# A change to a kernel

A Trainium2 kernel in raw Bass. Each change is traced through the code before it is run; then its result is given, and at the end why.

## The inputs

From the reference program:

~~~python
kernel_name = 'mk_decoder_postln_d2_seqx_r4_fa11b4'
~~~

The reference program's inputs, by name, type and shape:

~~~text
x: float32 [16, 256, 256]
ctx_512: float32 [16, 120, 128]
L0_attn_splat_centers: float32 [16, 16, 16]
L0_attn_splat_deltas: float32 [16, 16, 16]
L0_attn_splat_log_scales: float32 [16, 16]
L0_attn_splat_log_amplitudes: float32 [16, 16]
L0_attn_movement_scale: float32 []
L0_attn_temperature: float32 []
L0_attn_qkv_w: float32 [768, 256]
L0_attn_out_w: float32 [256, 256]
L0_xattn_Wq: float32 [256, 256]
L0_xattn_Wkv: float32 [512, 128]
L0_xattn_Wo: float32 [256, 256]
L0_ffn_router_w: float32 [256, 8]
L0_ffn_router_b: float32 [8]
L0_ffn_expert_w: float32 [8, 256, 256]
L0_ffn_expert_b: float32 [8, 256]
L1_attn_w_qkv: float32 [256, 768]
L1_attn_b_qkv: float32 [768]
L1_attn_w_out: float32 [256, 256]
L1_attn_b_out: float32 [256]
L1_xattn_ln1_g: float32 [256]
L1_xattn_ln1_b: float32 [256]
L1_xattn_ln2_g: float32 [256]
L1_xattn_ln2_b: float32 [256]
L1_xattn_a1_wq: float32 [16, 256, 32]
L1_xattn_a1_wk: float32 [16, 256, 32]
L1_xattn_a1_wv: float32 [16, 256, 32]
L1_xattn_a1_li1_w: float32 [512, 256]
L1_xattn_a1_li1_b: float32 [256]
L1_xattn_a1_lnx_g: float32 [256]
L1_xattn_a1_lnx_b: float32 [256]
L1_xattn_a1_lny_g: float32 [256]
L1_xattn_a1_lny_b: float32 [256]
L1_xattn_a1_ln3_g: float32 [256]
L1_xattn_a1_ln3_b: float32 [256]
L1_xattn_a1_li2_w: float32 [256, 1024]
L1_xattn_a1_li2_b: float32 [1024]
L1_xattn_a1_li3_w: float32 [1024, 256]
L1_xattn_a1_li3_b: float32 [256]
L1_xattn_a2_wq: float32 [16, 256, 32]
L1_xattn_a2_wk: float32 [16, 128, 32]
L1_xattn_a2_wv: float32 [16, 128, 32]
L1_xattn_a2_li1_w: float32 [512, 256]
L1_xattn_a2_li1_b: float32 [256]
L1_xattn_a2_lnx_g: float32 [256]
L1_xattn_a2_lnx_b: float32 [256]
L1_xattn_a2_lny_g: float32 [128]
L1_xattn_a2_lny_b: float32 [128]
L1_xattn_a2_ln3_g: float32 [256]
L1_xattn_a2_ln3_b: float32 [256]
L1_xattn_a2_li2_w: float32 [256, 1024]
L1_xattn_a2_li2_b: float32 [1024]
L1_xattn_a2_li3_w: float32 [1024, 256]
L1_xattn_a2_li3_b: float32 [256]
L1_ffn_expert_sel: float32 [16, 256]
L1_ffn_keys: float32 [16, 256, 64]
L1_ffn_values: float32 [16, 64, 256]
L1_ffn_route_scale: float32 [1]
~~~

## The kernel

This version passes the check below. Parts that the changes do not touch are left out, as marked.

~~~python
from contextlib import ExitStack
import concourse.bass as bass
from concourse import mybir
F32 = mybir.dt.float32
F16 = mybir.dt.float16
BF16 = mybir.dt.bfloat16
ALU = mybir.AluOpType
ACT = mybir.ActivationFunctionType
AX = mybir.AxisListType
P = 128
BATCH, TOK, DM, CTX_TOK, CTX_DIM = 16, 256, 256, 120, 128
LANES = 3
SETS = 2
HEADS = 16
NT = TOK // P
KT = DM // P
EPS = 1e-5
# ... lines 18 to 29 left out
PAIR = 2
# ... lines 31 to 45 left out
ATTNS = [
# ... lines 47 to 53 left out
class Counts:
    def __init__(self):
        self.increments, self.awaited = {}, {}
    def one(self, sem):
        self.increments[sem.num] = self.increments.get(sem.num, 0) + 1
        return 1
    def sent(self, sem):
        return self.increments.get(sem.num, 0)
    def upcoming(self, engine, sem, n=1):
        key = (str(engine.engine), sem.num)
        self.awaited[key] = self.awaited.get(key, 0) + n
        return self.awaited[key]
    def bank_of(self, engine, full):
        return (self.awaited[(str(engine.engine), full.num)] - 1) % RING
# ... lines 68 to 73 left out
def phase_order():
    phases, at, started = [], {}, 0
    for lane in LANE_ORDER:
        k, b = at.get(lane, (len(ATTNS), None))
        if k == len(ATTNS):
            k, b, started = 0, started, started + 1
        phases.append((k, b, lane))
        at[lane] = k + 1, b
    return phases
LANE = {b: lane for _, b, lane in phase_order()}
PHASES = [(k, b) for k, b, _ in phase_order()]
PHASE = {kb: p for p, kb in enumerate(PHASES)}
NEXT = {b: min((n for n in LANE if n > b and LANE[n] == LANE[b]), default=None) for b in LANE}
ORDER = [(k, b, h) for k, b in PHASES for h in heads_of(ATTNS[k])]
STEPS = len(ORDER) + PV_LAG
TAIL = len(ATTNS)
def low_on_pool(g):
    return g % PAIR == 1 and not ATTNS[ORDER[g][0]].keep_after
def ends_group(a, h):
    return h % a.group == a.group - 1 or h == HEADS - 1
CHAINS = [(k, b) for k in range(TAIL + 1) for b in range(BATCH)]
TURNS = 4
# ... lines 96 to 113 stand in the diff
        for stage, at in EARLY[k]:
            yield stage, first * TURNS_OF_PHASE + at
    last = PHASE[k, b] - 1 if k < TAIL else first + 1
    late = LATE_SOON[k] if k > 0 and last == first else LATE.get(k, LATE_OTHER)
    for stage, at in late:
# ... lines 119 to 138 stand in the diff
def decoder(nc, io, out):
    with ExitStack() as ctx:
        def sb(name, shape, dt=F32):
            return ctx.enter_context(nc.sbuf_tensor(name, shape, dt))
        def semaphore(name):
            return ctx.enter_context(nc.semaphore(name))
# ... lines 145 to 185 left out
        parity = sb("parity", [P, 2])
        zero_one = sb("zero_one", [P, 33], F16)
        inv_var = sb("inv_var", [P, KT])
# ... lines 189 to 196 stand in the diff
        xa = [sb(f"xa{s}", [P, NT, DM]) for s in range(LANES)]
        z = [sb(f"z{s}", [P, NT, DM]) for s in range(2)]
        cx = [sb(f"cx{s}", [P, CTX_DIM]) for s in range(LANES)]
        cxT = [t[:, 0:CTX_TOK] for t in cx]
        qT = [pair(f"q{s}", 4, TOK) for s in range(SETS)]
        kT = [pair(f"k{s}", 4, TOK) for s in range(SETS)]
        val = [pair(f"v{s}", NT * HEADS, 33) for s in range(SETS)]
        oT = pair("oT", 4, TOK)
# ... lines 205 to 210 stand in the diff
        hidT = pair("hidT", 4, TOK)
        xT, yT, xoT = inT[:, :, 0:KT, :], inT[:, :, KT:2 * KT, :], oT[:, :, 0:KT, :]
        xs = o_tok[:, :, 0:DM]
# ... lines 214 to 223 stand in the diff
        mr = sb("mr", [P, NT, 24])
        nmax = sb("nmax", [P, NT])
        esum = sb("esum", [P, NT])
# ... lines 227 to 234 left out
        bank = [ctx.enter_context(nc.psum_tensor(f"bank{i}", [P, 512], F32)) for i in range(8)]
# ... lines 236 to 245 left out
        c_in = [semaphore(f"c{s}_in") for s in range(LANES)]
# ... lines 247 to 252 left out
        z_ready = [semaphore(f"z_ready{s}") for s in range(LANES)]
        zo_ready = semaphore("zo_ready")
        zc_ready = semaphore("zc_ready")
        var_ready = semaphore("var_ready")
        rstd_ready = semaphore("rstd_ready")
# ... lines 258 to 261 left out
        dve_step = semaphore("dve_step")
        out_ready = semaphore("out_ready")
        out_done = [semaphore(f"out{s}_done") for s in range(2)]
        counts = Counts()
        one, sent, upcoming, bank_of = counts.one, counts.sent, counts.upcoming, counts.bank_of
        def load(e, i, dst, src):
            e.dma_start(dst, src).then_inc(w_ready[i], 16)
# ... lines 269 to 278 left out
        def add_weight(w, src, first=0):
# ... lines 280 to 282 left out
            for t in range(0, tiles, step_t):
                nt = min(step_t, tiles - t)
# ... lines 285 to 300 left out
        with nc.Block() as block:
            @block.sync
            def _(e):
# ... lines 304 to 331 left out
            def _(e):
# ... lines 333 to 373 left out
            def _(e):
# ... lines 375 to 382 left out
            def _(e):
# ... lines 384 to 429 left out
        with nc.Block() as block:
            freed, ready, raw_order, low_banks, high = {}, {}, [], [], {}
# ... lines 432 to 440 left out
            def loads_of(b):
                return sum(LANE[n] == LANE[b] for n in range(b + 1))
# ... lines 443 to 445 left out
            def _(e):
# ... lines 447 to 567 left out
                def exact_scores(pair):
                    k, b, _ = ORDER[pair[0]]
# ... lines 570 to 603 left out
                def weighted_values(g):
                    k, b, h = ORDER[g]
                    a, s = ATTNS[k], PHASE[k, b] % SETS
                    D = a.dim
# ... lines 608 to 613 left out
                    if a.keep_after:
                        e.wait_ge(pm_ready, upcoming(e, pm_ready))
# ... lines 616 to 645 left out
                def gates_transposed(chosen, k, b):
                    ps = slot("a", "gmT", k, b)
                    stream(ps, STREAM_GATES)
                    e.wait_ge(chosen, upcoming(e, chosen))
# ... lines 650 to 655 left out
                def gain_rows(i):
                    ps = slot("v", "gain")
                    for part in range(2):
                        last = mm(ps[:, :], ident_h[GROW:GROW + 2, GROW + i:GROW + i + 1].broadcast_to([2, P]),
                                  g_rows[:, part, :], start=part == 0, stop=part == 1)
                    last.then_inc(v_full, one(v_full))
                def hidden_layer(w1, w2, name, k, b, xT, hidT, bias=None, gates=None, low=None):
                    for part in range(2):
                        feature_major(w1, part * 4 * P, 4, xT, KT, TOK, name + str(part), k, b,
# ... lines 665 to 668 left out
                        if gates is not None:
                            for m in range(part * 4, part * 4 + 4, 2):
                                ps = slot("v", "mix")
                                for i in range(2):
                                    for p_ in range(2):
                                        last = mm(ps[:, i * TOK:(i + 1) * TOK], gates[:, m + i, :], gmT[:, p_, :],
                                                  start=p_ == 0, stop=p_ == 1)
                                last.then_inc(v_full, one(v_full))
                        if part == 0:
                            yield
                    yield
                    token_major(w2, 0, DM, hidT, 4, token_tiles, "v", k0=4,
                                halves=[(name + "1", k, b, m) for m in (0, 2)])
                    if k == 4:
                        gain_rows(1)
                    yield
                def between_attentions(k, b):
                    s = LANE[b]
                    if k > 0:
                        a = ATTNS[k - 1]
                        heads_done = o_done, groups_before(k - 1, b)
                        by = "act" if a.causal else "dve"
                        if a.causal:
                            to_raw("oT", k, b)
                        for f in range(0, a.tiles, 2):
                            transposes(o_tok, 2, "oT", k, b, first=f, by=by,
                                       after=heads_done if f == 0 else None, meanwhile=STREAM_HEADS)
                        yield
                        e.wait_ge(*has_high("oT", k, b))
                        w_out = (w_o0, w_o1, w_o2, w_li1[0], w_li1[1])[k - 1]
                        token_major(w_out, 0, DM, oT, a.tiles, token_tiles, "v",
                                    bias=(None, None, 0, 1, 2)[k - 1], low=("oT", k, b))
                        yield
                        if k == 3:
                            gain_rows(0)
                            yield
                            yield
                    if k == 2:
                        to_xT(x[s], z_ready[s], "xT_e", k, b)
                        yield
                        e.wait_ge(*has_high("xT_e", k, b))
                        token_major(w_router, 0, EXPERTS, xoT, KT, token_tiles, "v", low=("xT_e", k, b))
                        yield
                        gates_transposed(best_ready, k, b)
                        for n in range(EXPERTS):
                            if n in (1, 4):
                                yield
                            if n == 1:
                                e.wait_ge(*moved("gmT", k, b))
                                ps = slot("v")
                                for t in range(NT):
                                    last = product(ps[:, t * DM:(t + 1) * DM],
                                                   lambda gp, _: gmT[0:EXPERTS, gp, t * P:t * P + P],
                                                   lambda bp, _: b_exp[:, bp, :], 1)
                                last.then_inc(v_full, one(v_full))
                            token_major(w_exp, 0, DM, xoT, KT, token_tiles, "v", k0=n * KT)
                        yield
                    if k >= 4:
                        i = k - 4
                        to_xT(z[z_of(k, b)], zo_ready, "xoT", k, b, by="act")
                        yield
                        e.wait_ge(*has_high("xoT", k, b))
                        yield from hidden_layer(w_li2[i], w_li3[i], "hidden", k, b, xoT, hidT, bias=3 + i,
                                                low=("xoT", k, b))
                        if k == 4:
                            yield
                    if k == 5:
                        to_xT(z[z_of(k, b)], z_ready[s], "xT", k, b)
                        yield
                        e.wait_ge(*has_high("xT", k, b))
                        token_major(w_sel, 0, TOP_EXPERTS, tailT, KT, token_tiles, "a", "sel", k, b, low=("xT", k, b))
# ... lines 740 to 743 left out
                        yield from hidden_layer(w_keys, w_vals, "relu", k, b, tailT, hidT, gates=spread)
                        return
                    a = ATTNS[k]
                    if k == 0:
                        e.wait_ge(x_in[s], 16 * loads_of(b))
                        to_xT(x[s], None, "xT", k, b)
                    elif k < 3:
                        to_xT(x[s], z_ready[s], "xT", k, b)
                    else:
                        to_xT(z[z_of(k, b)], z_ready[s], "xT", k, b, by="act")
                    if k == 4:
                        e.wait_ge(zc_ready, upcoming(e, zc_ready))
                        ps = slot("a", "yT", k, b)
                        nc.tensor.transpose(ps[:, 0:CTX_TOK], cx[s][0:CTX_TOK, 0:CTX_DIM],
                                            ident[0:CTX_TOK, 0:CTX_TOK]).then_inc(a_full, one(a_full))
                    yield
                    e.wait_ge(*has_high("xT", k, b))
# ... lines 761 to 766 left out
                    for what, w, col, source, n, tok in (("q", w_q, col_q, xT, KT, TOK),
                                                         ("k", w_k, col_k, y, n_in, a.keys)):
                        if a.splat:
                            feature_major(w, col, a.tiles, source, n, tok, what + "_raw", k, b,
                                          low=("xT", k, b) if what == "q" else None)
# ... lines 772 to 774 left out
                            r0 = 4 * (raw_order.index((what + "_raw", k, b)) % 2)
                            ps = slot("a", what, k, b)
                            for t in range(KT):
                                o = ps[:, t * TOK:(t + 1) * TOK]
                                mm(o, minus2c[:, t], raw[:, r0 + t, :], start=True, stop=False)
                                last = mm(o, block16[:, :, :].rearrange("p a b -> p (a b)"),
                                          raw[:, r0 + KT + t, :], start=False, stop=True)
                            last.then_inc(a_full, one(a_full))
                        else:
                            direct = not a.causal and (a.dim == 32 or what == "q")
                            feature_major(w, col, a.tiles, source, n, tok, what, k, b,
                                          by="dve" if direct else "act", low=("xT", k, b) if what == "q" else None)
# ... lines 787 to 789 left out
                between = {(k, b): between_attentions(k, b) for k, b in CHAINS}
                for _ in between[FIRST_CHAIN]:
                    pass
# ... lines 793 to 807 stand in the diff
                moves = [0]
                def next_half():
                    n = moves[0]
# ... lines 811 to 814 left out
                def highs(*moves_of):
                    e.wait_ge(a_full, upcoming(e, a_full))
                    ps = ring_a[bank_of(e, a_full)]
                    for dst, src, scale in moves_of:
                        last = act(dst, src(ps), ACT.Copy, scale=scale)
                    last.then_inc(high_ready, one(high_ready))
                def to_features(ps, high, at, gain=None, offset=None):
                    src = ps[:, :].rearrange("p (t n) -> p t n", t=KT)
                    if offset is None:
                        act(high[:, 0], src, ACT.Copy)
                        return act(raw[:, at:at + KT, :], src, ACT.Copy)
                    for f in range(KT):
                        for dst in (high[:, 0, f, :], raw[:, at + f, :]):
                            last = act(dst, src[:, f, :], ACT.Identity, bias=offset[:, f:f + 1],
# ... lines 829 to 832 left out
                def next_features(xT, gain=None, offset=None):
# ... lines 834 to 837 left out
                    e.wait_ge(a_full, upcoming(e, a_full))
                    to_features(ring_a[bank_of(e, a_full)], xT, at, gain, offset).then_inc(a_done, one(a_done))
                def raw_tiles(tiles, n_tok, high=None, bias=None):
                    at = next_half()
                    for m in range(0, tiles, 2):
                        e.wait_ge(a_full, upcoming(e, a_full))
# ... lines 844 to 863 left out
                def exponentials(g):
                    a = ATTNS[ORDER[g][0]]
                    e.wait_ge(a_full, upcoming(e, a_full))
# ... lines 867 to 874 left out
                def hidden_layer(k, name, function, bias=None):
                    for part in range(2):
                        at = next_half()
                        for m in range(0, 4, 2):
                            e.wait_ge(a_full, upcoming(e, a_full))
# ... lines 880 to 891 left out
                def between_attentions(k, b):
                    s = PHASE[k, b] % SETS if k < TAIL else None
                    if k > 0:
                        a = ATTNS[k - 1]
                        if a.causal:
                            at = next_half()
                            e.wait_ge(a_full, upcoming(e, a_full))
                            ps = ring_a[bank_of(e, a_full)]
                            to_features(ps, oT, at, offset=bq2[:, 4:6]).then_inc(a_done, one(a_done))
# ... lines 901 to 908 left out
                    if k == 2:
                        next_features(xoT)
                        yield
                        e.wait_ge(nmax_ready, upcoming(e, nmax_ready))
# ... lines 913 to 917 left out
                        e.wait_ge(a_full, upcoming(e, a_full))
# ... lines 919 to 930 left out
                    if k == 5:
                        next_features(tailT)
                        yield
                        e.wait_ge(a_full, upcoming(e, a_full))
# ... lines 935 to 937 left out
                        e.wait_ge(a_full, upcoming(e, a_full))
# ... lines 939 to 946 left out
                    else:
                        i = k - 3
                        at = next_half()
                        e.wait_ge(a_full, upcoming(e, a_full))
# ... lines 951 to 955 left out
                        if i == 1:
                            e.wait_ge(a_full, upcoming(e, a_full))
# ... lines 958 to 963 left out
                    if a.splat:
                        for part in range(2):
# ... lines 966 to 968 left out
                            e.wait_ge(a_full, upcoming(e, a_full))
                            ps = ring_a[bank_of(e, a_full)]
                            for t in range(KT):
                                last = act(raw[:, at + t, :], ps[:, t * TOK:(t + 1) * TOK], ACT.Exp,
# ... lines 973 to 989 left out
                    value_tiles(a, s)
                    yield
                between = {(k, b): between_attentions(k, b) for k, b in CHAINS}
# ... lines 993 to 1023 stand in the diff
                def gain(s):
                    e.wait_ge(v_full, upcoming(e, v_full))
                    rows = ring_v[bank_of(e, v_full)][:, :].rearrange("p (c a n) -> p c a n", c=2, a=1)
                    for c, op, done in ((0, ALU.mult, dve_step), (1, ALU.add, v_done)):
                        v.scalar_tensor_tensor(xa[s][:, :, :], rows[:, c].broadcast_to([P, NT, DM]), 1 / W_SCALE,
                                               xa[s][:, :, :], ALU.mult, op).then_inc(done, one(done))
                        e.wait_ge(done, sent(done))
                def low_part(low, src, high):
                    return v.tensor_tensor(low, src, high, ALU.subtract)
                def split(src, high, low, scale=None):
                    if scale is None:
                        v.tensor_copy(high, src).then_inc(dve_step, one(dve_step))
                        e.wait_ge(dve_step, sent(dve_step))
                        return v.tensor_tensor(low, src, high, ALU.subtract)
                    v.tensor_scalar(high, src, scale, None, ALU.mult).then_inc(dve_step, one(dve_step))
                    e.wait_ge(dve_step, sent(dve_step))
# ... lines 1040 to 1048 left out
                def next_bank():
                    e.wait_ge(high_ready, upcoming(e, high_ready))
                    return ring_a[low_banks[(counts.awaited[(str(e.engine), high_ready.num)]) - 1]]
# ... lines 1052 to 1097 left out
                def row_maxima(g):
                    k, b, h = ORDER[g]
                    e.wait_ge(v_full, upcoming(e, v_full))
# ... lines 1101 to 1111 left out
                def normalise(g):
# ... lines 1113 to 1116 left out
                    if sent(o_done) > 0:
                        e.wait_ge(o_done, sent(o_done))
                    e.wait_ge(o_full, upcoming(e, o_full))
# ... lines 1120 to 1122 left out
                    e.wait_ge(dve_step, sent(dve_step))
                    dst = o_tok[:, :, first * D:(h + 1) * D].rearrange("p t (h d) -> p t h d", d=D)
# ... lines 1125 to 1127 left out
                def add_bank(dst, other, scale=1 / W_SCALE):
                    e.wait_ge(v_full, upcoming(e, v_full))
                    ps = ring_v[bank_of(e, v_full)][:, :].rearrange("p (t n) -> p t n", t=NT)
                    v.scalar_tensor_tensor(dst[:, :, :], ps, scale, other[:, :, :],
                                           ALU.mult, ALU.add).then_inc(v_done, one(v_done))
                    e.wait_ge(v_done, sent(v_done))
                def hidden_layer(name, k, b, hidT, dst, gated=False):
                    for part in range(2):
# ... lines 1136 to 1139 left out
                        for m in (0, 2):
                            e.wait_ge(*moved(name + str(part), k, b, m))
                            tiles = raw[:, at + m:at + m + 2, :]
                            if gated:
                                r = tiles.rearrange("p t n -> p (t n)")
                                e.wait_ge(v_full, upcoming(e, v_full))
                                v.tensor_tensor(r, ring_v[bank_of(e, v_full)][:, :], r, ALU.mult
                                                ).then_inc(v_done, one(v_done))
                                e.wait_ge(v_done, sent(v_done))
# ... lines 1149 to 1152 left out
                def choose_best():
                    e.wait_ge(v_full, upcoming(e, v_full))
                    v.scalar_tensor_tensor(
# ... lines 1156 to 1158 left out
                        ALU.mult, ALU.add).then_inc(v_done, one(v_done))
                    e.wait_ge(v_done, sent(v_done))
                    for t in range(NT):
                        v.max(top8[:, t], lg[:, t, 0:EXPERTS]).then_inc(dve_step, one(dve_step))
                    e.wait_ge(dve_step, sent(dve_step))
                    v.tensor_copy(lgv[:, :, 0:1], top8[:, :, 0:1]).then_inc(dve_step, one(dve_step))
                    v.tensor_scalar(nmax[:, :], top8[:, :, 0], -1.0, None, ALU.mult).then_inc(nmax_ready, one(nmax_ready))
                    e.wait_ge(dve_step, sent(dve_step))
                    for t in range(NT):
                        v.match_replace(mr[:, t, 0:16], lgv[:, t], lg[:, t], MARK).then_inc(dve_step, one(dve_step))
                    e.wait_ge(dve_step, sent(dve_step))
                    v.tensor_scalar(gm[:, :, 0:EXPERTS], mr[:, :, 0:EXPERTS], MARK, None, ALU.is_equal).then_inc(dve_step, one(dve_step))
                    e.wait_ge(exps_ready, upcoming(e, exps_ready))
                    v.reciprocal(gate[:, :], esum[:, :]).then_inc(dve_step, one(dve_step))
                    e.wait_ge(dve_step, sent(dve_step))
# ... lines 1174 to 1176 left out
                    e.wait_ge(dve_step, sent(dve_step))
# ... lines 1178 to 1180 left out
                    e.wait_ge(dve_step, sent(dve_step))
                def choose_four(k, b):
                    e.wait_ge(*moved("sel", k, b))
                    v.tensor_scalar(ex[:, :, :], ex[:, :, :], 1.0, None, ALU.add).then_inc(dve_step, one(dve_step))
                    e.wait_ge(dve_step, sent(dve_step))
                    v.reciprocal(pe16[:, :, 0:16], ex[:, :, :]).then_inc(dve_step, one(dve_step))
                    e.wait_ge(dve_step, sent(dve_step))
                    for t in range(NT):
                        v.max(top8[:, t], pe16[:, t, 0:16]).then_inc(dve_step, one(dve_step))
                    e.wait_ge(dve_step, sent(dve_step))
                    v.tensor_copy(pv[:, :, 0:TOP_K], top8[:, :, 0:TOP_K]).then_inc(dve_step, one(dve_step))
                    v.tensor_reduce(gate[:, :], top8[:, :, 0:TOP_K], AX.X, ALU.add).then_inc(dve_step, one(dve_step))
                    e.wait_ge(dve_step, sent(dve_step))
# ... lines 1194 to 1196 left out
                    e.wait_ge(dve_step, sent(dve_step))
                    v.reciprocal(gate[:, :], gate[:, :]).then_inc(dve_step, one(dve_step))
                    e.wait_ge(dve_step, sent(dve_step))
# ... lines 1200 to 1202 left out
                    e.wait_ge(dve_step, sent(dve_step))
# ... lines 1204 to 1206 left out
                    e.wait_ge(dve_step, sent(dve_step))
# ... lines 1208 to 1212 left out
                def between_attentions(k, b):
                    s = LANE[b]
                    zk = None if k < 3 else z[z_of(k, b)]
                    if k > 0:
                        a = ATTNS[k - 1]
                        if a.causal:
                            at = next_half("oT", k, b)
                            low_part(oT[:, 1, 0:a.tiles, :], raw[:, at:at + a.tiles, :], oT[:, 0, 0:a.tiles, :]
                                     ).then_inc(split_done, one(split_done))
                        else:
                            for f in range(0, a.tiles, 2):
                                lows(oT[:, 1, f:f + 2, :], oT[:, 0, f:f + 2, :])
# ... lines 1225 to 1245 stand in the diff
                        yield
                        choose_best()
                        yield
                        for n in range(EXPERTS):
# ... lines 1250 to 1253 left out
                            e.wait_ge(v_full, upcoming(e, v_full))
                            ps = ring_v[bank_of(e, v_full)]
                            for t in range(NT):
                                signal = dve_step if t < NT - 1 else v_done
                                v.scalar_tensor_tensor(x[s][:, t, :], ps[:, t * DM:(t + 1) * DM],
                                                       gmw[:, t, n:n + 1], x[s][:, t, :],
# ... lines 1260 to 1266 stand in the diff
                        low_part(xoT[:, 1], raw[:, at:at + KT, :], xoT[:, 0]).then_inc(split_done, one(split_done))
                        e.wait_ge(xa_ready, upcoming(e, xa_ready))
# ... lines 1269 to 1284 stand in the diff
                        yield
                        choose_four(k, b)
# ... lines 1287 to 1293 stand in the diff
                        return
                    a = ATTNS[k]
                    if k == 1:
# ... lines 1297 to 1306 stand in the diff
                        at = next_half("xT", k, b)
                        low_part(inT[:, 1], raw[:, at:at + 4, :], inT[:, 0]).then_inc(split_done, one(split_done))
                    else:
                        at = next_half("yT", k, b)
                        low_part(xT[:, 1], raw[:, at:at + KT, :], xT[:, 0]).then_inc(dve_step, one(dve_step))
                        low_part(yT[:, 1, 0, 0:CTX_TOK], raw[:, at + 2, 0:CTX_TOK], yT[:, 0, 0, 0:CTX_TOK]
                                 ).then_inc(split_done, one(split_done))
                    yield
                    for what in ("q", "k"):
                        if a.splat:
                            at = next_half(what + "_raw", k, b)
                            v.tensor_tensor(raw[:, at + KT:at + 2 * KT, :], raw[:, at:at + 2, :],
                                            raw[:, at:at + 2, :], ALU.mult).then_inc(split_done, one(split_done))
# ... lines 1320 to 1327 left out
                between = {(k, b): between_attentions(k, b) for k, b in CHAINS}
                for _ in between[FIRST_CHAIN]:
                    pass
                for n in range(0, STEPS, PAIR):
# ... lines 1332 to 1354 stand in the diff
                    e.wait_ge(*moved("p", m))
                    n = a.key_tiles[0][1]
                    cols = TOK * len(a.key_tiles) - (P if a.causal else 0)
# ... lines 1358 to 1369 left out
                def between_attentions(k, b):
                    s = LANE[b]
                    if k > 0:
# ... lines 1373 to 1379 stand in the diff
                        if k == 3:
                            root()
                            yield
                            root()
                            yield
                    if k == 2:
                        for step in ("xT_e", "router", "best", "experts"):
# ... lines 1387 to 1392 stand in the diff
                        root()
                        yield
                        if k == 4:
                            root()
                            yield
                    if k == 5:
                        for step in ("xT", "sel", "gates", "r0", "r1"):
                            yield
# ... lines 1401 to 1408 stand in the diff
                between = {(k, b): between_attentions(k, b) for k, b in CHAINS}
# ... lines 1410 to 1424 stand in the diff
                    e.dma_start(dst, src).then_inc(sem, 16)
                def rows_of(t, b):
                    return t[b].rearrange("(t p) f -> p t f", p=P)
# ... lines 1428 to 1431 left out
                def fetch_ctx_t(b, last=None):
                    if last is not None:
                        e.wait_ge(*moved("yT", 4, last))
                    fetch(cxT[LANE[b]], io["ctx_t"][b], c_in[LANE[b]])
                def fetch_ctx(b):
                    e.wait_ge(*was_split("xT", 1, b))
                    fetch(cx[LANE[b]][0:CTX_TOK, :], io["ctx"][b], c_in[LANE[b]])
                def send(b):
                    e.wait_ge(*moved("out", b))
                    s = z_of(TAIL, b)
# ... lines 1442 to 1445 left out
                    fetch_ctx_t(b)
                for (chain, stage), _ in sorted(PLACE.items(), key=lambda item: item[1]):
                    k, b = chain
# ... lines 1449 to 1455 stand in the diff
                    if (k, stage) == (4, "xT") and following is not None:
                        fetch_ctx_t(following, b)
                for s in range(2):
                    e.wait_ge(out_done[s], 16 * sum(z_of(TAIL, b) == s for b in range(BATCH)))
def laid_out(i):
# ... lines 1461 to 1466 left out
    d = {
        "x": np_("x"),
        "ctx": np_("ctx_512"),
# ... lines 1470 to 1525 left out
~~~

## The check

Each version is built for the chip and then run in the instruction-level simulator with its race detector on. The run must end, and the outputs must be finite and agree with the reference within bounds. A version can fail by a data race, a semaphore race, a deadlock, NaN or inf, wrong values, a read of memory that it has not written, or a refusal by the build. The simulator fills memory that was never written with NaN and refuses most reads of bytes that still belong to an earlier tile. The race detector takes semaphore waits and drains, with what follows from them, as order. Queue order serves between TensorE's matmuls and transposes, except in the row-tile case below; on another engine it does not order a compute instruction's write after an earlier compute instruction's read, whatever the distance. It also counts as data races, when nothing orders them, two engines on one PSUM bank and 32-partition quadrant, reads included; two matmuls from different row tiles of one tiling mode into one bank and quadrant; and two Pool instructions in which different Q7 cores both read or both write the same 16 partitions, the cores being counted from each operand's start partition. A wait on an engine's compute instruction covers its earlier compute instructions. Most reads of SBUF or PSUM bytes last written under another tensor's name are refused, padding included.

## Change 1, to the kernel above

~~~diff
--- before.py
+++ after.py
@@ -96,18 +96,23 @@
 TURNS_OF_PHASE = HEADS // PAIR * TURNS
 EARLY = {
     0: (),
-    1: (("oT", 7), ("out", 9)),
-    2: (("oT", 7), ("out", 9), ("xT_e", 12), ("router", 14), ("best", 18), ("experts", 21), ("experts2", 25)),
-    3: (("oT", 7), ("out", 9), ("norm2", 13), ("norm3", 17)),
-    4: (("oT", 7), ("out", 9), ("xoT", 12), ("h0", 14), ("h1", 17), ("h2", 20), ("norm3", 25)),
-    TAIL: (("oT", 7), ("out", 9), ("xoT", 12), ("h0", 14), ("h1", 17), ("h2", 20), ("xT", 25), ("sel", 28)),
+    1: (("oT", 9), ("out", 11), ("out2", 12)),
+    2: (("oT", 9), ("out", 11), ("out2", 12), ("xT_e", 15), ("router", 17), ("best", 21), ("experts", 23),
+        ("experts2", 27), ("experts3", 28)),
+    3: (("oT", 9), ("out", 11), ("norm2", 13), ("norm3", 16), ("norm4", 18)),
+    4: (("oT", 9), ("out", 11), ("out2", 12), ("ctx", 13), ("ctx2", 14), ("xoT", 15), ("h0", 17), ("h1", 20),
+        ("h2", 23), ("norm3", 25), ("norm4", 27)),
+    TAIL: (("oT", 9), ("out", 11), ("out2", 12), ("xoT", 15), ("h0", 17), ("h1", 20), ("h2", 23), ("h3", 24),
+           ("xT", 27), ("sel", 29)),
 }
 LATE = {
-    0: (("xT", 0), ("q_raw", 3), ("q", 6), ("k_raw", 11), ("k", 13), ("v", 19)),
-    TAIL: (("gates", 2), ("r0", 4), ("r1", 7), ("r2", 10)),
+    0: (("xT", 1), ("q_raw", 3), ("q", 7), ("k_raw", 11), ("k", 14), ("v", 19)),
+    TAIL: (("gates", 2), ("r0", 4), ("r1", 7), ("r2", 10), ("r3", 11)),
 }
 LATE_OTHER = (("xT", 3), ("q", 8), ("k", 13), ("v", 19))
-LATE_SOON = {1: (("xT", 14), ("q", 18), ("k", 22), ("v", 26)), 3: (("xT", 21), ("q", 24), ("k", 27), ("v", 29))}
+LATE_SOON = {1: (("xT", 16), ("q", 19), ("k", 23), ("v", 27)), 3: (("xT", 22), ("q", 25), ("k", 28), ("v", 30))}
+VECTOR_ONLY = ("out2", "experts3", "norm4", "h3", "r3", "ctx2")
+LAG = {"tensor": 0, "scalar": 0, "vector": 0, "gpsimd": 0}
 def places(k, b):
     if k > 0:
         first = PHASE[k - 1, b] + 1
@@ -119,20 +124,24 @@
         yield stage, last * TURNS_OF_PHASE + at
 PLACE = {(chain, stage): at for chain in CHAINS for stage, at in places(*chain)}
 FIRST_CHAIN = (0, PHASES[0][1])
-def timetable():
+def has_stage(engine, stage):
+    if stage in VECTOR_ONLY:
+        return engine == "vector"
+    return stage != "ctx" or engine in ("vector", "gpsimd")
+def timetable(engine):
     table = {}
-    for (chain, _), at in sorted(PLACE.items(), key=lambda item: (item[1], item[0][0][0])):
-        if chain != FIRST_CHAIN:
-            table.setdefault(at, []).append(chain)
+    for (chain, stage), at in sorted(PLACE.items(), key=lambda item: (item[1], item[0][0][0])):
+        if chain != FIRST_CHAIN and has_stage(engine, stage):
+            table.setdefault(at + LAG[engine], []).append(chain)
     return table
-TIMETABLE = timetable()
-def turn(between, n, m):
-    for chain in TIMETABLE.get(n // PAIR * TURNS + m, ()):
+TIMETABLE = {engine: timetable(engine) for engine in LAG}
+def turn(engine, between, n, m):
+    for chain in TIMETABLE[engine].get(n // PAIR * TURNS + m, ()):
         next(between[chain])
-def finish(between):
-    for at in sorted(TIMETABLE):
+def finish(engine, between):
+    for at in sorted(TIMETABLE[engine]):
         if at >= STEPS // PAIR * TURNS:
-            for chain in TIMETABLE[at]:
+            for chain in TIMETABLE[engine][at]:
                 next(between[chain])
 def z_of(k, b):
     return (PHASE[k - 1, b] + 1) % 2
@@ -189,8 +198,6 @@
         w_bias = sb("w_bias", [P, KT])
         k_scale = sb("k_scale", [P, 2, KT])
         s_small = sb("s_small", [P, 16])
-        cen = sb("cen", [P, 2, KT, 16])
-        dlt = sb("dlt", [P, 2, KT, 16])
         minus_half = sb("minus_half", [P, NT])
         p_log = sb("p_log", [P, 1])
         x = [sb(f"x{s}", [P, NT, DM]) for s in range(LANES)]
@@ -205,6 +212,7 @@
         inT = pair("inT", 4, TOK)
         tailT = pair("tailT", KT, TOK)
         raw = sb("raw", [P, 8, TOK])
+        cen, dlt = (raw[:, i, 0:4 * 16].rearrange("p (o t s) -> p o t s", o=2, t=KT) for i in range(2))
         o_tok = sb("o_tok", [P, NT, 512])
         p32 = sb("p32", [P, PBUF32, NT * TOK])
         prob = sb("prob", [P, 2, PBUF, NT * TOK], F16)
@@ -214,10 +222,10 @@
         probm = sb("probm", [P, 2, MBUF, NT, P], F16)
         negm = sb("negm", [P, HEADS * NT], F16)
         recip = sb("recip", [P, NT, HEADS // 2])
-        stats = sb("stats", [P, NT, 6])
-        mv = sb("mv", [P, NT, 2])
-        veps = sb("veps", [P, NT])
-        rstd = sb("rstd", [P, NT])
+        stats = [sb(f"stats{i}", [P, NT, 6]) for i in range(2)]
+        mv = [sb(f"mv{i}", [P, NT, 2]) for i in range(2)]
+        veps = [sb(f"veps{i}", [P, NT]) for i in range(2)]
+        rstd = [sb(f"rstd{i}", [P, NT]) for i in range(2)]
         lg = sb("lg", [P, NT, 16])
         lgv = sb("lgv", [P, NT, 8])
         top8 = sb("top8", [P, NT, 8])
@@ -793,15 +801,15 @@
                 for n in range(0, STEPS, PAIR):
                     if n < len(ORDER):
                         row_scores((n, n + 1))
-                    turn(between, n, 0)
+                    turn("tensor", between, n, 0)
                     if 0 <= n - EXACT_LAG < len(ORDER):
                         exact_scores((n - EXACT_LAG, n - EXACT_LAG + 1))
-                    turn(between, n, 1)
+                    turn("tensor", between, n, 1)
                     for i in range(PAIR):
                         if n >= PV_LAG:
                             weighted_values(n - PV_LAG + i)
-                        turn(between, n, 2 + i)
-                finish(between)
+                        turn("tensor", between, n, 2 + i)
+                finish("tensor", between)
             @block.scalar
             def _(e):
                 act = nc.scalar.activation
@@ -993,31 +1001,38 @@
                 for _ in between[FIRST_CHAIN]:
                     pass
                 for n in range(0, STEPS, PAIR):
-                    turn(between, n, 0)
+                    turn("scalar", between, n, 0)
                     for g in (n - EXACT_LAG, n - EXACT_LAG + 1):
                         if 0 <= g < len(ORDER):
                             exponentials(g)
                     for m in range(1, TURNS):
-                        turn(between, n, m)
-                finish(between)
+                        turn("scalar", between, n, m)
+                finish("scalar", between)
             @block.vector
             def _(e):
                 v = nc.vector
                 moves = [0]
                 def flat(t):
                     return t[:, :, :].rearrange("p t f -> p (t f)")
-                def norm(src, dst, ready=dve_step, n=P, nt=NT):
+                norms = [0]
+                def norm_begin(src, n=P, nt=NT):
+                    i = norms[0] % 2
+                    norms[0] += 1
                     for t in range(nt):
-                        v.bn_stats(stats[0:n, t], src[0:n, t, :]).then_inc(dve_step, one(dve_step))
+                        v.bn_stats(stats[i][0:n, t], src[0:n, t, :]).then_inc(dve_step, one(dve_step))
                     e.wait_ge(dve_step, sent(dve_step))
                     for t in range(nt):
-                        v.bn_aggr(mv[0:n, t], stats[0:n, t]).then_inc(dve_step, one(dve_step))
-                    e.wait_ge(dve_step, sent(dve_step))
-                    v.tensor_scalar(veps[0:n, 0:nt], mv[0:n, 0:nt, 1], EPS, None, ALU.add).then_inc(var_ready, one(var_ready))
-                    e.wait_ge(rstd_ready, upcoming(e, rstd_ready))
+                        v.bn_aggr(mv[i][0:n, t], stats[i][0:n, t]).then_inc(dve_step, one(dve_step))
+                    e.wait_ge(dve_step, sent(dve_step))
+                    v.tensor_scalar(veps[i][0:n, 0:nt], mv[i][0:n, 0:nt, 1], EPS, None, ALU.add
+                                    ).then_inc(var_ready, one(var_ready))
+                    return norms[0]
+                def norm_end(number, src, dst, ready=dve_step, n=P, nt=NT):
+                    i = (number - 1) % 2
+                    e.wait_ge(rstd_ready, number)
                     for t in range(nt):
                         signal = dve_step if t < nt - 1 else ready
-                        v.tensor_scalar(dst[0:n, t, :], src[0:n, t, :], mv[0:n, t, 0:1], rstd[0:n, t:t + 1],
+                        v.tensor_scalar(dst[0:n, t, :], src[0:n, t, :], mv[i][0:n, t, 0:1], rstd[i][0:n, t:t + 1],
                                         ALU.subtract, ALU.mult).then_inc(signal, one(signal))
                     e.wait_ge(dve_step, sent(dve_step))
                     e.wait_ge(ready, sent(ready))
@@ -1225,21 +1240,29 @@
                         yield
                         if k <= 2:
                             add_bank(x[s], x[s])
-                            norm(x[s], x[s], z_ready[s])
+                            number = norm_begin(x[s])
+                            yield
+                            norm_end(number, x[s], x[s], z_ready[s])
                         elif k == 3:
                             add_bank(x[s], x[s])
-                            norm(x[s], x[s])
+                            number = norm_begin(x[s])
                         else:
                             wait_sent(k, b)
                             add_bank(xs, xa[s])
-                            norm(xs, zk, zo_ready)
+                            number = norm_begin(xs)
+                            yield
+                            norm_end(number, xs, zk, zo_ready)
                         yield
                         if k == 3:
-                            norm(x[s], xa[s])
+                            norm_end(number, x[s], x[s])
+                            number = norm_begin(x[s])
+                            yield
+                            norm_end(number, x[s], xa[s])
                             gain(s)
+                            number = norm_begin(xa[s])
                             yield
                             wait_sent(k, b)
-                            norm(xa[s], zk, z_ready[s])
+                            norm_end(number, xa[s], zk, z_ready[s])
                             yield
                     if k == 2:
                         split_xT(xoT, "xT_e", k, b)
@@ -1260,7 +1283,16 @@
                                                        ALU.mult, ALU.add).then_inc(signal, one(signal))
                             e.wait_ge(dve_step, sent(dve_step))
                             e.wait_ge(v_done, sent(v_done))
-                        norm(x[s], x[s], z_ready[s])
+                        number = norm_begin(x[s])
+                        yield
+                        norm_end(number, x[s], x[s], z_ready[s])
+                        yield
+                    if k == 4:
+                        e.wait_ge(c_in[s], 16 * 2 * loads_of(b))
+                        own = cx[s][:, :].rearrange("p (a f) -> p a f", a=1)
+                        number = norm_begin(own, n=CTX_TOK, nt=1)
+                        yield
+                        norm_end(number, own, own, zc_ready, n=CTX_TOK, nt=1)
                         yield
                     if k >= 4:
                         at = next_half("xoT", k, b)
@@ -1269,16 +1301,21 @@
                         yield
                         yield from hidden_layer("hidden", k, b, hidT, xa[s])
                         if k == 4:
-                            norm(xa[s], xa[s])
+                            number = norm_begin(xa[s])
+                            yield
+                            norm_end(number, xa[s], xa[s])
                             gain(s)
-                            yield
-                            norm(xa[s], zk, z_ready[s])
+                            number = norm_begin(xa[s])
+                            yield
+                            norm_end(number, xa[s], zk, z_ready[s])
                             yield
                         else:
                             v.tensor_tensor(flat(zk), flat(x[s]), flat(xa[s]), ALU.add).then_inc(x_free, one(x_free))
                             e.wait_ge(x_free, sent(x_free))
                             freed["x", b] = x_free, sent(x_free)
-                            norm(zk, zk, z_ready[s])
+                            number = norm_begin(zk)
+                            yield
+                            norm_end(number, zk, zk, z_ready[s])
                             yield
                     if k == 5:
                         split_xT(tailT, "xT", k, b)
@@ -1287,7 +1324,9 @@
                         yield
                         yield
                         yield from hidden_layer("relu", k, b, hidT, zk, gated=True)
-                        norm(zk, zk, out_ready)
+                        number = norm_begin(zk)
+                        yield
+                        norm_end(number, zk, zk, out_ready)
                         freed["out", b] = out_ready, sent(out_ready)
                         sends[z_of(k, b)] += 1
                         yield
@@ -1297,10 +1336,6 @@
                         e.wait_ge(c_in[s], 16 * (2 * loads_of(b) - 1))
                         split(cxT[s], yT[:, 0, 0, 0:CTX_TOK], yT[:, 1, 0, 0:CTX_TOK]
                               ).then_inc(dve_step, one(dve_step))
-                    if k == 4:
-                        e.wait_ge(c_in[s], 16 * 2 * loads_of(b))
-                        own = cx[s][:, :].rearrange("p (a f) -> p a f", a=1)
-                        norm(own, own, zc_ready, n=CTX_TOK, nt=1)
                     if k < 3:
                         split_xT(xT, "xT", k, b)
                     elif k == 3:
@@ -1332,23 +1367,24 @@
                     for g in (n, n + 1):
                         if g < len(ORDER):
                             row_maxima(g)
-                    turn(between, n, 0)
+                    turn("vector", between, n, 0)
                     for g in (n - EXACT_LAG, n - EXACT_LAG + 1):
                         if 0 <= g < len(ORDER) and not low_on_pool(g):
                             low_exponentials(g)
-                    turn(between, n, 1)
-                    turn(between, n, 2)
+                    turn("vector", between, n, 1)
+                    turn("vector", between, n, 2)
                     for g in (n - PV_LAG, n - PV_LAG + 1):
                         if g >= 0 and ends_group(ATTNS[ORDER[g][0]], ORDER[g][2]):
                             normalise(g)
-                    turn(between, n, 3)
-                finish(between)
+                    turn("vector", between, n, 3)
+                finish("vector", between)
             @block.gpsimd
             def _(e):
                 g = nc.gpsimd
                 def root(n=P, nt=NT):
                     e.wait_ge(var_ready, upcoming(e, var_ready))
-                    g.tensor_tensor(rstd[0:n, 0:nt], veps[0:n, 0:nt],
+                    i = sent(rstd_ready) % 2
+                    g.tensor_tensor(rstd[i][0:n, 0:nt], veps[i][0:n, 0:nt],
                                     minus_half[0:n, 0:nt], ALU.pow).then_inc(rstd_ready, one(rstd_ready))
                 def low_exponentials(m):
                     a = ATTNS[ORDER[m][0]]
@@ -1373,7 +1409,6 @@
                         yield
                         root()
                         if k >= 4:
-                            e.wait_ge(zo_ready, upcoming(e, zo_ready))
                             g.tensor_tensor(xa[s][:, :, :], xa[s][:, :, :], xs,
                                             ALU.add).then_inc(xa_ready, one(xa_ready))
                         yield
@@ -1387,6 +1422,9 @@
                             yield
                         root()
                         yield
+                    if k == 4:
+                        root(CTX_TOK, 1)
+                        yield
                     if k >= 4:
                         for step in ("xoT", "h0", "h1"):
                             yield
@@ -1401,8 +1439,6 @@
                         root()
                         yield
                         return
-                    if k == 4:
-                        root(CTX_TOK, 1)
                     for step in ("xT", "q_raw", "q", "k_raw", "k", "v"):
                         if ATTNS[k].splat or "raw" not in step:
                             yield
@@ -1410,15 +1446,15 @@
                 for _ in between[FIRST_CHAIN]:
                     pass
                 for n in range(0, STEPS, PAIR):
-                    turn(between, n, 0)
+                    turn("gpsimd", between, n, 0)
                     for head in (n - EXACT_LAG, n - EXACT_LAG + 1):
                         if 0 <= head < len(ORDER) and low_on_pool(head):
                             low_exponentials(head)
                         if 0 <= head < len(ORDER) and ATTNS[ORDER[head][0]].keep_after:
                             masked_exponentials(head)
                     for m in range(1, TURNS):
-                        turn(between, n, m)
-                finish(between)
+                        turn("gpsimd", between, n, m)
+                finish("gpsimd", between)
             @block.sync
             def _(e):
                 def fetch(dst, src, sem):
@@ -1449,7 +1485,7 @@
                     following = NEXT[b]
                     if (k, stage) == (TAIL, "h2") and following is not None:
                         fetch_x(following, b)
-                    if (k, stage) == (TAIL, "r2"):
+                    if (k, stage) == (TAIL, "r3"):
                         send(b)
                     if (k, stage) == (1, "xT"):
                         fetch_ctx(b)
~~~

### Trace

1. The diff, in order.
   - EARLY, LATE and LATE_SOON move stages to other turns and add out2, ctx, ctx2, experts3, norm4, h3 and r3. VECTOR_ONLY and LAG (all 0) are new.
   - `timetable(engine)` filters stages; `turn` and `finish` take an engine.
   - cen and dlt become views of raw, rows 0 and 1, columns 0:64.
   - stats, mv, veps and rstd become two buffers each.
   - Tensor, scalar, vector and Pool loops: only the `turn` and `finish` calls change. No tensor chain code changes.
   - Vector: `norm` splits into `norm_begin`/`norm_end`, with a new yield between. The ctx norm moves earlier, and k == 3 and k == 4 stages are recut.
   - Pool: root uses `rstd[i]`; the `zo_ready` wait goes; root for ctx moves earlier.
   - Sync: `send` moves from r2 to r3.

2. cen and dlt: 2*KT*16 = 64 columns each, so the rearrange fits and the two rows are disjoint. The bytes belong to tensor raw under every use, so no name clash arises. Their users lie in left-out lines. Raw's main-block traffic starts after the first Block closes.

3. Do the buffer indices agree? The first `norm_begin` takes i = 0 and returns 1; `norm_end(1)` uses (1-1)%2 = 0. Pool's first root has sent(rstd_ready) = 0, so i = 0. The second takes 1 in all three places, the third 0. Root counts for k == 3: the vector begins at out, norm2 and norm3, and Pool has root at out plus two. For k == 4, ctx begins once and Pool has `root(CTX_TOK, 1)` in its ctx stage. These agree.

4. Can three norms be open at once? At turn 11, chain TAIL's r2 norm (begun at 10) can still be open when out begins, since equal turns sort by k and r3 comes last when out belongs to a chain of lower k. That makes two. r3 then closes it before turn 12. Reuse of a buffer follows `norm_end`, which waits on its own completions before the next `var_ready`; Pool's overwrite of `rstd[i]` is ordered by that. This closes.

5. The removed `zo_ready` wait on Pool: Pool now does xa += xs while the vector runs `norm_end(number, xs, zk, zo_ready)`. Pool has waited for `var_ready` in root, and that increment follows `e.wait_ge(dve_step, ...)` after bn_stats and the v_done wait of `add_bank`. So the write of xs and the read of xa by `add_bank` are complete. After that both engines only read xs, and the vector writes zk, not xa. The later vector accesses to xa come after `e.wait_ge(xa_ready, ...)`. Normalise writes o_tok before turn 15 only if a group ended by then; group sizes are in left-out lines. The bank of 512 and 33-wide values, with a recip of 8 heads, suggest groups near 7 or 8, whose first end falls later.

6. Stage counts per engine. Vector k == 3: oT, out, norm2, norm3, norm4, five yields before the xT stage. Tensor k == 3: oT, out, then `gain_rows(0)`, yield, yield, which are norm2 and norm3; norm4 is vector-only. Counts agree, but which stage holds the gain is a separate matter.

7. Where is the gain bank consumed? Tensor runs `gain_rows(0)` in stage norm2, turn 13, and increments v_full. The old vector code ran `norm(x[s], xa[s])` and `gain(s)` in that same norm2 stage. The new vector code runs `norm_end`, `norm_begin`, `yield` in norm2, and `norm_end(number, x[s], xa[s])`, `gain(s)` in norm3, turn 16. The v ring is matched only by count: `bank_of` is (awaited - 1) % RING, so both sides must keep one order.

8. Real numbers. Turn 13 of a phase is pair 3, m = 1; turn 16 is pair 4, m = 0. Say v_full stands at c after the pair 3 entries and earlier stage entries.
   - Tensor: gain rows are entry c+1 (turn 13). Pair 4 opens with `row_scores((n, n + 1))`, entries c+2 and c+3 for head 8 and the pair's other head, before `turn("tensor", between, n, 0)`.
   - Vector: pair 4 opens with `row_maxima(g)` for the same two heads, before `turn("vector", between, n, 0)`. Each has `e.wait_ge(v_full, upcoming(e, v_full))`. They take entries c+1 and c+2. `gain(s)` then takes c+3.
   So head 8's maxima come from the gain rows, the other head's from head 8's scores, and xa is multiplied by and added to the other head's scores.

9. Could another stage put the orders right? At turns 14 and 15 no v entry of this chain is made by tensor for k == 3. Late stages only add entries at their own turns, equally on both engines. `row_maxima` waits unconditionally. Nothing printed defers the gain entry.

10. The same for k == 4. Tensor's third hidden part ends with `if k == 4: gain_rows(1)` in h2, turn 23 (pair 5, m = 3). Vector now begins the norm in h2 and runs `gain(s)` in norm3, turn 25 (pair 6, m = 1). Pair 6's row scores and `row_maxima` lie between, so the swap repeats. Before, both sat in h2.

11. What does the swap do to order? Each consumer waits for the count of the bank it reads and signals v_done once per entry, so the tensor reuses banks by position after the actual read. No race or lack of increments follows: entries produced equal entries consumed, and every awaited entry is already issued. The banks hold written values. `gain` reads 512 columns of score sums, finite; the following layer norm keeps xa finite. Wrong row maxima shift the exponentials; a large shift could overflow or empty a row sum, which the left-out scales decide.

12. Other placements: `send` at r3 follows the vector's `out_ready`, placed in r3. `fetch_ctx` stays under its split wait. The ctx norm at 13 waits for the same c_in count. tensor's `zc_ready` wait comes at norm3-then-xT, later.

13. Weighing: the gain entry mismatch is certain on every schedule and hits every k == 3 and k == 4 chain. It changes data without breaking synchronisation. The forecast is finite wrong outputs, with NaN from badly shifted exponentials as the second possibility.

Verdict before the run: it gives wrong values (chance of passing: 4 in 100).

### Result

The version produced NaN or inf.

~~~text
NonfiniteError: stats1 has 256 nonfinite elements, 33.33333333333333%
~~~

## Trying a fix

Steps 7, 8 and 10 found this. The 256 nonfinite of 768 elements in `stats1` fit two of six `bn_stats` outputs per partition, likely overflow after swapped banks. Moving `gain_rows(0)` and `gain_rows(1)` to tensor's norm3 stages restores v_full order at both places while keeping the split norms.

~~~diff
--- before.py
+++ after.py
@@ -688,6 +688,4 @@
                     token_major(w2, 0, DM, hidT, 4, token_tiles, "v", k0=4,
                                 halves=[(name + "1", k, b, m) for m in (0, 2)])
-                    if k == 4:
-                        gain_rows(1)
                     yield
                 def between_attentions(k, b):
@@ -709,6 +707,6 @@
                         yield
                         if k == 3:
+                            yield
                             gain_rows(0)
-                            yield
                             yield
                     if k == 2:
@@ -740,4 +738,5 @@
                                                 low=("xoT", k, b))
                         if k == 4:
+                            gain_rows(1)
                             yield
                     if k == 5:
~~~

Tensor now issues each gain bank at turn 16 or 25, after that pair's row scores, and the vector consumes it there after the same pair's `row_maxima`. Yield counts and totals of v_full and v_done stay equal. The remaining risk is a second fault that the nonfinite stop hid, such as a race on the reused raw rows, xs without the zo_ready wait, or a stage order in left-out lines. The recount finds none, so a pass is likely. Chance of passing: 86 in 100.

The patched version passed the check.

The patched version passed, so the gain order was the only fault that the check could show; it was not run on a chip. The patch cures the fault by restoring one fill and read order, adds no wait and gives up no split norm. The moves of `gain_rows(0)` and `gain_rows(1)` were tested only together. That overflow made the nonfinite values stays likely, not shown.

## Why change 1 failed

The v ring is matched by count alone: `bank_of` returns `(self.awaited[...] - 1) % RING`, so tensor's fills and the vector engine's reads must come in one order. Before the change each `gain_rows` and its `gain(s)` shared a stage, norm2 or h2, so no other fill came between them. The rule comes from the code. A chip would pair the same wrong banks, so it would be harmed too (not run).

The trace in hindsight. Steps 7 to 10 reached the cause, and their turns, pairs and entries recount correctly. Step 11 claimed more than it had shown: "gain reads 512 columns of score sums, finite; the following layer norm keeps xa finite." It assumed that the norm protects its own input. The printed code has `gain(s)` followed at once by `number = norm_begin(xa[s])`, whose `bn_stats` runs before anything is scaled down, so huge finite values could overflow there. The message names only `stats1`, not the norm that wrote it, so it does not show whether this `bn_stats` or a later one overflowed. Row maxima taken from a foreign bank also remove the bound on the exponentials. Step 11 named that overflow, yet step 13 ranked NaN second. With head 8's maximum unrelated to its scores, nonfinite values deserved the first place.

Step 5 argued from guessed group sizes ("near 7 or 8"). The printed bound is only `HEADS // 2` heads in `recip`, so that point was not closed by printed lines. The patched version left those lines alone and passed, so no race arose there in the check.

To carry over. When the fill or the read of an entry in a ring matched by count moves to another turn, earlier or later, check that the other side moves past the same entries. If row maxima come from the wrong bank, treat overflow in the exponentials as a leading outcome; if a gain does, treat overflow in the next `bn_stats` as one.
